# A change to a kernel

A Trainium2 kernel in Tile for eight cores. Each change is traced through the code before it is run; then its result is given, and at the end why.

## The inputs

From the reference program:

~~~python
kernel_name = 'mk_sandwich_d1_jaxref_r8_5be1b3'
~~~

The reference program's inputs, by name, type and shape, before any split over the cores:

~~~text
L0_attn_hidden_states: bfloat16 [2, 2048, 256]
L0_attn_ln_w: bfloat16 [256]
L0_attn_ln_b: bfloat16 [256]
L0_attn_W_in: bfloat16 [256, 1288]
L0_attn_dt_bias: bfloat16 [8]
L0_attn_A_log: bfloat16 [8]
L0_attn_D: bfloat16 [8]
L0_attn_norm_w: bfloat16 [512]
L0_attn_W_out: bfloat16 [512, 256]
L0_attn_fc1_w: bfloat16 [256, 1024]
L0_attn_fc1_b: bfloat16 [1024]
L0_attn_fc2_w: bfloat16 [1024, 256]
L0_attn_fc2_b: bfloat16 [256]
L0_ffn_gate_w: bfloat16 [8, 256]
L0_ffn_w1: bfloat16 [8, 176, 256]
L0_ffn_w2: bfloat16 [8, 176, 256]
L0_ffn_w3: bfloat16 [8, 256, 176]
L0_ffn_sw1: bfloat16 [352, 256]
L0_ffn_sw2: bfloat16 [352, 256]
L0_ffn_sw3: bfloat16 [256, 352]
~~~

## The kernel

This version passes the check below.

~~~python
import numpy as np
import ml_dtypes
import concourse.bass as bass
import concourse.tile as tile
from concourse import mybir
from concourse.libnrt import (
    TRN2_NUM_CORES_PER_NODE,
    PhysicalAddress,
    get_dma_mask_from_physical,
    logical_to_physical_core_id,
)
from concourse.kernels.custom_comms.operand import DstId, remote_transfer
F32 = mybir.dt.float32
BF = mybir.dt.bfloat16
U32 = mybir.dt.uint32
ALU = mybir.AluOpType
ACT = mybir.ActivationFunctionType
AX = mybir.AxisListType
GROUPS = [list(range(8))]
EPS = 1e-5
A8 = ("core_a", "core_b", "hbm")
def input_shard_spec():
    return {
        "L0_attn_hidden_states": ("core_a", ("core_b", "hbm"), None),
        "L0_ffn_w1": (A8, None, None),
        "L0_ffn_w2": (A8, None, None),
        "L0_ffn_w3": (None, A8, None),
        "L0_ffn_sw1": (A8, None),
        "L0_ffn_sw2": (A8, None),
        "L0_ffn_sw3": (A8, None),
    }
def _route(slot):
    phys = [logical_to_physical_core_id(lg, slot, trn_type="TRN2") for lg in range(TRN2_NUM_CORES_PER_NODE)]
    res = {}
    for lg, ps in enumerate(phys):
        first = lg - lg % 8
        pd = phys[first]
        total = sum(bin(get_dma_mask_from_physical(q, pd)).count("1") for q in phys[first:first + 8])
        res[ps] = (lg % 8, pd, get_dma_mask_from_physical(ps, pd), total)
    return res
def _consts():
    k = np.arange(128)
    ident = np.eye(128)
    ones = np.ones((128, 128))
    maskneg = np.where(k[:, None] > k[None, :], -30000.0, 0.0)
    sel_c = np.zeros((128, 8))
    sel_n = np.zeros((128, 8))
    for r in range(24):
        sel_c[r, r % 8] = 1.0
        sel_n[r, r % 8] = -1.0
        sel_n[24 + r, r % 8] = 1.0
    sel_e = np.zeros((128, 4, 2, 64))
    for i in range(4):
        for gg in range(2):
            sel_e[:, i, gg, :] = sel_c[:, gg * 4 + i][:, None]
    cb = np.concatenate([ident, ones, sel_c, sel_n, sel_e.reshape(128, 512), maskneg], axis=1).astype(ml_dtypes.bfloat16)
    tri_u = (k[:, None] <= k[None, :]).astype(np.float32)
    tri_s = (k[:, None] > k[None, :]).astype(np.float32)
    cf = np.concatenate([tri_u, tri_s, np.ones((128, 128), np.float32)], axis=1).astype(np.float32)
    tab = np.zeros((8, 128, 6), np.float32)
    for me in range(8):
        for j in range(3):
            tab[me, :, j] = 1.0 if j < me % 4 else 0.0
            tab[me, :, 3 + j] = 0.0 if j < me % 4 else 1.0
    return cb, cf, tab
def kernel(tc, ins, outs):
    nc = tc.nc
    g = {k[3:].replace("attn_", "").replace("ffn_", ""): v for k, v in ins.items()}
    out = outs[0]
    cb_np, cf_np, tab_np = _consts()
    cb_d = nc.inline_tensor(cb_np, name="cb_d")
    cf_d = nc.inline_tensor(cf_np, name="cf_d")
    tab_d = nc.inline_tensor(tab_np, name="tab_d")
    ENG = mybir.EngineType
    def mm(o, l, r, start, stop):
        return nc.tensor.matmul(o, lhsT=l, rhs=r, start=start, stop=stop)
    def drain(*gens):
        gens = [(iter(x[0]), x[1]) if isinstance(x, tuple) else (iter(x), 1) for x in gens]
        while gens:
            for x in list(gens):
                for _ in range(x[1]):
                    if next(x[0], "end") == "end":
                        gens.remove(x)
                        break
    V, S, P = nc.vector, nc.scalar, nc.gpsimd
    with tc.sbuf_pool(name="w", bufs=1) as wp, tc.sbuf_pool(name="a", bufs=1) as ap, \
            tc.sbuf_pool(name="r", bufs=3) as rp, tc.psum_pool(name="ps", bufs=6) as pp, \
            tc.psum_pool(name="pacc", bufs=2) as pap, \
            tc.manual_schedule(engines={ENG.PE, ENG.Activation, ENG.DVE, ENG.Pool}):
        def ps(shape, dt=F32):
            return pp.tile(shape, dt, name="ps", tag="ps")
        def acc(shape=[128, 2, 256]):
            return pap.tile(shape, F32, name="acc", tag="acc")
        S.preload_act_table_set("natural_log_exp_and_others")
        x = ap.tile([128, 4, 256], BF, name="x")
        nc.sync.dma_start(out=x[:], in_=g["hidden_states"].rearrange("b (c p) d -> p (b c) d", p=128))
        cb = wp.tile([128, 912], BF, name="cb")
        nc.scalar.dma_start(out=cb[:], in_=cb_d[:, :])
        wv = g["W_in"].rearrange("(k p) n -> p k n", p=128)
        lnv = wp.tile([4, 128], BF, name="lnv")
        nc.sync.dma_start(out=lnv[0:2, :], in_=g["ln_w"].rearrange("(k p) -> k p", p=128))
        nc.sync.dma_start(out=lnv[2:4, :], in_=g["ln_b"].rearrange("(k p) -> k p", p=128))
        win = wp.tile([128, 2, 776], BF, name="win")
        nc.sync.dma_start(out=win[:], in_=wv[:, :, 512:1288])
        rowt = wp.tile([1, 280], BF, name="rowt")
        nc.sync.dma_start(out=rowt[0:1, 0:8], in_=g["dt_bias"][:].unsqueeze(0))
        nc.sync.dma_start(out=rowt[0:1, 8:16], in_=g["A_log"][:].unsqueeze(0))
        cf = wp.tile([128, 384], F32, name="cf")
        nc.sync.dma_start(out=cf[:], in_=cf_d[:, :])
        w3r = wp.tile([32, 8, 220], BF, name="w3r")
        nc.sync.dma_start(out=w3r[:, :, 0:176], in_=g["w3"].rearrange("e c i -> c e i"))
        nc.sync.dma_start(out=w3r[:, :, 176:220], in_=g["sw3"].rearrange("c (r j) -> c r j", r=8))
        wr = wp.tile([110, 2, 2, 256], BF, name="wr")
        for m, (wn, sn) in enumerate((("w1", "sw1"), ("w2", "sw2"))):
            nc.sync.dma_start(out=wr[:, m, 0, :], in_=g[wn][0, 0:110, :])
            nc.sync.dma_start(out=wr[0:66, m, 1, :], in_=g[wn][0, 110:176, :])
            nc.sync.dma_start(out=wr[66:110, m, 1, :], in_=g[sn][:, :])
        wzr = wp.tile([128, 2, 512], BF, name="wzr")
        nc.sync.dma_start(out=wzr[:], in_=wv[:, :, 0:512])
        nc.sync.dma_start(out=rowt[0:1, 16:24], in_=g["D"][:].unsqueeze(0))
        nc.sync.dma_start(out=rowt[0:1, 24:280], in_=g["fc2_b"][:].unsqueeze(0))
        vec = wp.tile([12, 128], BF, name="vec")
        nc.sync.dma_start(out=vec[0:8, :], in_=g["fc1_b"].rearrange("(k p) -> k p", p=128))
        nw = g["norm_w"].rearrange("(g i p) -> i g p", g=2, i=4)
        nc.sync.dma_start(out=vec[8:12, :].rearrange("i (g p) -> i g p", g=2), in_=nw)
        gwr = wp.tile([8, 256], BF, name="gwr")
        nc.sync.dma_start(out=gwr[:], in_=g["gate_w"][:, :])
        fc1 = wp.tile([128, 2, 1024], BF, name="fc1")
        nc.sync.dma_start(out=fc1[:], in_=g["fc1_w"].rearrange("(k p) n -> p k n", p=128))
        tab = wp.tile([128, 6], F32, name="tab")
        pid = nc.sync.partition_id()
        nc.sync.dma_start(out=tab[:], in_=tab_d[bass.ds(pid, 1), :, :].rearrange("o p f -> p (o f)"))
        fc2 = wp.tile([128, 8, 256], BF, name="fc2")
        nc.sync.dma_start(out=fc2[:], in_=g["fc2_w"].rearrange("(k p) n -> p k n", p=128))
        wo = wp.tile([128, 4, 256], BF, name="wo")
        for gg in range(2):
            nc.sync.dma_start(out=wo[64 * gg:64 * gg + 64, :, :],
                              in_=g["W_out"].rearrange("(g i p) n -> g p i n", g=2, i=4)[gg])
        ident = cb[:, 0:128]
        ones_bf = cb[:, 128:256]
        sel_c = cb[:, 256:264]
        sel_n = cb[:, 264:272]
        sel_e = cb[:, 272:784].rearrange("p (i q) -> p i q", i=4)
        maskneg = cb[:, 784:912]
        tri_u, tri_s, ones_f = cf[:, 0:128], cf[:, 128:256], cf[:, 256:384]
        wm = wp.tile([128, 512], BF, name="wm")
        V.memset(wm[:], 0.0)
        wps0 = ps([128, 512])
        for _ in range(9):
            mm(wps0[:], wm[:, 0:128], wm[:], True, True)
        epst = wp.tile([128, 2], F32, name="epst")
        P.memset(epst[:, 0:1], EPS)
        P.memset(epst[:, 1:2], EPS * EPS)
        mhalf = wp.tile([128, 2], F32, name="mhalf")
        P.memset(mhalf[:], -0.5)
        spl = ap.tile([128, 4, 128], BF, name="spl")
        P.memset(spl[:], 0.0)
        bt = ap.tile([128, 512], BF, name="bt")
        wsend = wp.tile([128, 16, 88], BF, name="wsend")
        P.memset(wsend[:, 12:16, :], 0.0)
        w3p = wp.tile([32, 14, 8, 16], BF, name="w3p")
        P.memset(w3p[:, 13], 0.0)
        iot = wp.tile([128, 8], F32, name="iot")
        P.iota(iot[:], pattern=[[1, 8]], base=0, channel_multiplier=0, allow_small_or_imprecise_dtypes=True)
        sbd = ap.tile([128, 4, 4, 128], BF, name="sbd")
        P.memset(sbd[:], 0.0)
        lcw = ap.tile([128, 3, 4], F32, name="lcw")
        P.memset(lcw[:], 1.0)
        def pw(dst):
            P.tensor_tensor(out=dst, in0=dst, in1=mhalf[:, 0:dst.shape[-1]], op=ALU.pow)
        vpid = V.partition_id()
        base = (vpid // 4) * 4
        st = ap.tile([128, 4, 6], F32, name="st0")
        mv = ap.tile([128, 4, 2], F32, name="mv0")
        rs = ap.tile([128, 4, 3], F32, name="rs0")
        xh = ap.tile([128, 4, 256], BF, name="xh")
        hsT = ap.tile([128, 2, 512], BF, name="hsT")
        vps = ps([128, 16], BF)
        nc.tensor.transpose(vps[:, 0:4], lnv[:], cb[0:4, 0:4])
        vecs = wp.tile([128, 16], F32, name="vecs")
        for a in range(2):
            cs = slice(2 * a, 2 * a + 2)
            for c in (2 * a, 2 * a + 1):
                V.bn_stats(out=st[:, c, :], in_=x[:, c, :])
            for c in (2 * a, 2 * a + 1):
                V.bn_aggr(out=mv[:, c, :], in_=st[:, c, :])
            S.activation(out=rs[:, cs, 1], in_=mv[:, cs, 1], func=ACT.Ln, scale=1.0 + EPS, bias=epst[:, 1:2])
            S.activation(out=rs[:, cs, 1], in_=rs[:, cs, 1], func=ACT.Exp, scale=-0.5)
        S.activation(out=rs[:, :, 0], in_=mv[:, :, 1], func=ACT.Ln, bias=epst[:, 0:1])
        S.activation(out=rs[:, :, 0], in_=rs[:, :, 0], func=ACT.Exp, scale=-0.5)
        V.tensor_copy(out=vecs[:, 0:4], in_=vps[:, 0:4])
        tps = [[ps([128, 256], BF) for _ in range(2)] for _ in range(2)]
        for a in range(2):
            for c in (2 * a, 2 * a + 1):
                V.tensor_scalar(out=xh[:, c, :], in0=x[:, c, :], scalar1=mv[:, c, 0:1], scalar2=rs[:, c, 1:2],
                                op0=ALU.subtract, op1=ALU.mult)
        for a in range(2):
            for c in (2 * a, 2 * a + 1):
                for k in range(2):
                    nc.tensor.transpose(tps[a][k][:, (c % 2) * 128:(c % 2) * 128 + 128], xh[:, c, k * 128:(k + 1) * 128], ident)
            ta = slice(a * 256, a * 256 + 256)
            V.tensor_scalar(out=hsT[:, 0, ta], in0=tps[a][0][:], scalar1=vecs[:, 0:1], scalar2=vecs[:, 2:3],
                            op0=ALU.mult, op1=ALU.add)
            S.activation(out=hsT[:, 1, ta], in_=tps[a][1][:], func=ACT.Identity, scale=vecs[:, 1:2], bias=vecs[:, 3:4])
        wc = wp.tile([128, 2, 4, 2, 64], BF, name="wc")
        wz = wp.tile([128, 2, 4, 2, 64], BF, name="wz")
        for k in range(2):
            P.tensor_copy(out=wc[:, k], in_=win[:, k, 256:768].rearrange("p (g i n) -> p i g n", g=2, i=4))
        P.tensor_copy(out=w3p[:, 0:13], in_=w3r[:, :, 0:208].rearrange("c e (b j) -> c b e j", j=16))
        P.tensor_copy(out=w3p[:, 13, :, 0:12], in_=w3r[:, :, 208:220])
        rps = ps([128, 40])
        mm(rps[:, 0:8], ones_bf[0:1, :], rowt[:, 8:16], True, True)
        negA = wp.tile([128, 8], F32, name="negA")
        s1 = ap.tile([128, 4, 256], F32, name="s1")
        def res0(c):
            V.tensor_scalar(out=s1[:, c, :], in0=x[:, c, :], scalar1=mv[:, c, 0:1], scalar2=rs[:, c, 0:1],
                            op0=ALU.subtract, op1=ALU.mult)
        dtps = ps([128, 4, 8])
        mm(dtps[:], ones_bf[0:1, :], rowt[:, 0:8].unsqueeze(1).to_broadcast([1, 4, 8]), True, False)
        for c in range(4):
            for k in range(2):
                mm(dtps[:, c, :], hsT[:, k, c * 128:(c + 1) * 128], win[:, k, 768:776], False, c == 3 and k == 1)
        dts = ap.tile([128, 8, 32], F32, name="dts")
        def d4(i):
            return dts[:, i, :].rearrange("p (c h) -> p c h", c=4)
        xt = ap.tile([128, 4, 256], BF, name="xt")
        spv = spl[:, :, 0:24].rearrange("p c (j h) -> p j c h", j=3)
        spd = spl[:, :, 24:48].rearrange("p c (j h) -> p j c h", j=3)
        rem = ap.tile([128, 4, 8], F32, name="rem")
        remd = ap.tile([128, 4, 8], F32, name="remd")
        nb = ap.tile([128, 4, 8], F32, name="nb")
        dv, dn, du, dw, dl, dd, da, dln = range(8)
        CT = ap.tile([128, 4, 512], BF, name="CT")
        S.activation(out=d4(dn), in_=dtps[:], func=ACT.Abs)
        S.activation(out=dts[:, du, :], in_=dts[:, dn, :], func=ACT.Exp, scale=-1.0)
        S.activation(out=dts[:, dl, :], in_=dts[:, du, :], func=ACT.Ln, bias=1.0)
        S.activation(out=negA[:], in_=rps[:, 0:8], func=ACT.Exp)
        for c in range(4):
            res0(c)
        V.tensor_scalar(out=dts[:, dw, :], in0=dts[:, du, :], scalar1=1.0, scalar2=-1.0, op0=ALU.add, op1=ALU.add)
        V.tensor_sub(out=dts[:, dw, :], in0=dts[:, du, :], in1=dts[:, dw, :])
        V.scalar_tensor_tensor(out=d4(dw), in0=dtps[:], scalar=0.0, in1=d4(dw), op0=ALU.max, op1=ALU.add)
        V.tensor_add(out=dts[:, dd, :], in0=dts[:, dw, :], in1=dts[:, dl, :])
        V.scalar_tensor_tensor(out=d4(da), in0=d4(dd), scalar=-1.0, in1=negA[:].unsqueeze(1).to_broadcast([128, 4, 8]), op0=ALU.mult, op1=ALU.mult)
        V.tensor_scalar(out=dts[:, dn, :], in0=dts[:, dd, :], scalar1=2.0 ** -60, scalar2=None, op0=ALU.max)
        V.tensor_scalar(out=dts[:, da, :], in0=dts[:, da, :], scalar1=-110.0, scalar2=None, op0=ALU.max)
        tp_ = {}
        for c in range(4):
            tp_[c] = ps([128, 256])
            for k in range(2):
                mm(tp_[c][:], hsT[:, k, c * 128:(c + 1) * 128], win[:, k, 0:256], k == 0, k == 1)
            if c < 2:
                S.copy(out=xt[:, c, :], in_=tp_[c][:])
        S.activation(out=dts[:, dln, :], in_=dts[:, dn, :], func=ACT.Ln)
        for c in (2, 3):
            S.copy(out=xt[:, c, :], in_=tp_[c][:])
        V.tensor_tensor(out=d4(dln), in0=d4(dln), in1=dtps[:], op=ALU.min)
        V.tensor_copy(out=spd[:, 0], in_=d4(dln))
        V.tensor_sub(out=remd[:], in0=d4(dln), in1=spd[:, 0])
        V.tensor_copy(out=spd[:, 1], in_=remd[:])
        V.tensor_sub(out=spd[:, 2], in0=remd[:], in1=spd[:, 1])
        cps_ = {}
        def ctp(i):
            cps_[i] = ps([128, 512])
            for k in range(2):
                mm(cps_[i][:], wc[:, k, i].rearrange("p g n -> p (g n)"), hsT[:, k, :], k == 0, k == 1)
        def cte(i):
            S.copy(out=CT[:, i, :], in_=cps_[i][:])
        cps = ps([128, 3, 32])
        bp = ps([128, 512])
        for k in range(2):
            mm(bp[:], win[:, k, 128:256], hsT[:, k, :], k == 0, k == 1)
        S.copy(out=bt[:], in_=bp[:])
        ctp(0)
        mm(cps[:, 0, :], tri_u, dts[:, da, :], True, True)
        mm(cps[:, 1, :], tri_s, dts[:, da, :], True, True)
        mm(cps[:, 2, :], ones_f, dts[:, da, :], True, True)
        cte(0)
        ctp(1)
        ctp(2)
        c4 = cps[:, 0, :].rearrange("p (c h) -> p c h", c=4)
        V.tensor_copy(out=spv[:, 0], in_=c4)
        V.tensor_sub(out=rem[:], in0=c4, in1=spv[:, 0])
        V.tensor_sub(out=spv[:, 1], in0=c4, in1=spv[:, 0])
        wst = ap.tile([128, 32], F32, name="wst")
        V.tensor_tensor(out=wst[:], in0=cps[:, 1, :], in1=dts[:, dln, :], op=ALU.add)
        V.tensor_sub(out=spv[:, 2], in0=rem[:], in1=spv[:, 1])
        V.tensor_tensor(out=nb[:], in0=d4(dln), in1=c4, op=ALU.subtract)
        S.activation(out=wst[:], in_=wst[:], func=ACT.Exp)
        totg = ap.tile([128, 4, 4], F32, name="totg")
        for gg in range(2):
            V.tensor_copy(out=totg[64 * gg:64 * gg + 64, :, :],
                          in_=cps[64 * gg:64 * gg + 64, 2, :].rearrange("p (c h) -> p c h", c=4)[:, :, gg * 4:gg * 4 + 4])
        stp = ps([128, 512], BF)
        for c in range(4):
            nc.tensor.transpose(stp[:, c * 128:(c + 1) * 128], spl[:, c, :], ident)
        T = ap.tile([128, 512], BF, name="T")
        V.tensor_copy(out=T[:], in_=stp[:])
        ctp(3)
        edec = ap.tile([128, 4, 4], F32, name="edec")
        cte(1)
        S.activation(out=edec[:], in_=totg[:], func=ACT.Exp)
        cte(2)
        cte(3)
        msg = ap.tile([128, 260], F32, name="msg")
        xw = ap.tile([128, 4, 8, 64], BF, name="xw")
        for c in range(4):
            (V if c % 2 else P).tensor_tensor(
                out=xw[:, c].rearrange("p (g i) q -> p g i q", g=2),
                in0=xt[:, c, 0:128].rearrange("p (g q) -> p g q", g=2).unsqueeze(2).to_broadcast([128, 2, 4, 64]),
                in1=wst[:, c * 8:c * 8 + 8].rearrange("p (g i) -> p g i", g=2).unsqueeze(3).to_broadcast([128, 2, 4, 64]),
                op=ALU.mult)
        epre = ap.tile([128, 4, 4], F32, name="epre")
        V.tensor_copy(out=epre[:, 0, :], in_=edec[:, 0, :])
        for c in range(1, 4):
            V.tensor_mul(out=epre[:, c, :] if c < 3 else msg[:, 256:260], in0=epre[:, c - 1, :], in1=edec[:, c, :])
        TS = ap.tile([128, 3, 4, 64], F32, name="TS")
        tmpS = ap.tile([128, 4, 64], F32, name="tmpS")
        def gen_st():
            for c in range(4):
                sp = ps([128, 4, 64])
                for gg in range(2):
                    mm(sp[64 * gg:64 * gg + 64], xt[:, c, 128 + gg * 64:192 + gg * 64], xw[:, c, gg * 4:gg * 4 + 4, :], True, True)
                dst = TS[:, c] if c < 3 else msg[:, 0:256].rearrange("p (i q) -> p i q", i=4)
                if c == 0:
                    V.tensor_copy(out=dst, in_=sp[:])
                else:
                    V.tensor_tensor(out=dst, in0=tmpS[:], in1=sp[:], op=ALU.add)
                if c < 3:
                    V.tensor_tensor(out=tmpS[:], in0=TS[:, c], in1=edec[:, c + 1, :].unsqueeze(2).to_broadcast([128, 4, 64]), op=ALU.mult)
                yield
        M = ap.tile([128, 4, 2, 512], BF, name="M")
        def gen_M(crange):
            for c in crange:
                tcs = slice(c * 128, c * 128 + 128)
                Ls = []
                for gg in range(2):
                    dp = acc([128, 4, 128])
                    mm(dp[:], ident, maskneg.unsqueeze(1).to_broadcast([128, 4, 128]), True, False)
                    if gg == 1:
                        mm(dp[:], T[:, tcs], sel_n[:, gg * 4:gg * 4 + 4].unsqueeze(2).to_broadcast([128, 4, 128]), False, False)
                    for i in range(4):
                        mm(dp[:, i, :], sel_c[:, gg * 4 + i:gg * 4 + i + 1].to_broadcast([128, 128]), T[:, tcs], False, i == 3)
                    L = rp.tile([128, 4, 128], BF, name="L")
                    if gg == 1:
                        S.activation(out=L[:], in_=dp[:], func=ACT.Exp)
                    else:
                        for i in range(4):
                            h = gg * 4 + i
                            S.activation(out=L[:, i, :], in_=dp[:, i, :], func=ACT.Exp, bias=nb[:, c, h:h + 1])
                    Ls.append(L)
                    if gg == 0:
                        yield
                gps_ = [ps([128, 4, 128]) for _ in range(2)]
                for gg in range(2):
                    hs_ = slice(64 * gg, 64 * gg + 64)
                    mm(gps_[gg][:], bt[hs_, tcs], CT[hs_, :, tcs], True, True)
                for gg in range(2):
                    V.tensor_tensor(out=M[:, c, gg, :].rearrange("p (i t) -> p i t", i=4), in0=gps_[gg][:], in1=Ls[gg][:], op=ALU.mult)
                yield
        CE = ap.tile([128, 4, 512], BF, name="CE")
        def gen_CE():
            for i in range(4):
                ep = ps([128, 512])
                mm(ep[:], sel_e[:, i, :], T[:], True, True)
                E_ = rp.tile([128, 512], BF, name="E_")
                S.activation(out=E_[:], in_=ep[:], func=ACT.Exp)
                V.tensor_tensor(out=CE[:, i, :], in0=CT[:, i, :], in1=E_[:], op=ALU.mult)
                yield
        W = wp.tile([128, 8, 1408], BF, name="W")
        gwT = wp.tile([128, 2, 8], BF, name="gwT")
        Dd = wp.tile([128, 8, 128], BF, name="Dd")
        rowb = wp.tile([128, 264], F32, name="rowb")
        def gen_W():
            wps = ps([128, 4, 220], BF)
            for m in range(2):
                for k in range(2):
                    for hh in range(2):
                        nc.tensor.transpose(wps[:, m * 2 + k, hh * 110:hh * 110 + 110], wr[:, m, hh, k * 128:k * 128 + 128],
                                            cb[0:110, 0:110])
            wsu = wsend[:, :, 0:56].rearrange("p j (q b) -> p q j b", q=4)
            for q in range(4):
                S.copy(out=wsu[:, q, :, 0:13], in_=wps[:, q, 0:208].rearrange("p (b j) -> p j b", j=16))
                if q % 2:
                    yield
            S.copy(out=wsu[:, :, 0:12, 13], in_=wps[:, :, 208:220])
            w3ps = ps([128, 14, 32], BF)
            for b in range(14):
                nc.tensor.transpose(w3ps[:, b, :], w3p[:, b].rearrange("c e j -> c (e j)"), cb[0:32, 0:32])
            S.copy(out=wsend[:, 0:14, 56:88], in_=w3ps[:])
            yield
            gps = ps([128, 2, 8], BF)
            for k in range(2):
                nc.tensor.transpose(gps[:, k, :], gwr[:, k * 128:k * 128 + 128], cb[0:8, 0:8])
            S.copy(out=gwT[:], in_=gps[:])
            yield
        smsg = ap.tile([128, 8, 260], F32, name="smsg")
        prod = ap.tile([128, 3, 4, 64], F32, name="prod")
        Siv = ap.tile([128, 4, 64], F32, name="Si")
        def gen_si():
            eg = smsg[:, bass.ds(base, 3), 256:260]
            gf = ap.tile([128, 3, 4], F32, name="gf")
            u_, v_ = (tab[:, 3 * q:3 * q + 3].unsqueeze(2).to_broadcast([128, 3, 4]) for q in range(2))
            V.tensor_tensor(out=gf[:], in0=eg, in1=u_, op=ALU.mult)
            V.tensor_tensor(out=gf[:], in0=gf[:], in1=v_, op=ALU.add)
            yield
            V.tensor_tensor(out=lcw[:, 0], in0=gf[:, 1], in1=gf[:, 2], op=ALU.mult)
            V.tensor_copy(out=lcw[:, 1], in_=gf[:, 2])
            V.tensor_tensor(out=lcw[:], in0=lcw[:], in1=u_, op=ALU.mult)
            yield
            V.tensor_tensor(out=prod[:], in0=smsg[:, bass.ds(base, 3), 0:256].rearrange("p j (i q) -> p j i q", i=4),
                            in1=lcw[:].unsqueeze(3).to_broadcast([128, 3, 4, 64]), op=ALU.mult)
            yield
            V.tensor_add(out=prod[:, 0], in0=prod[:, 0], in1=prod[:, 1])
            yield
            V.tensor_add(out=Siv[:], in0=prod[:, 0], in1=prod[:, 2])
            yield
            for c in range(4):
                eng = V if c < 2 else P
                if c == 0:
                    for gg in range(2):
                        hs_ = slice(64 * gg, 64 * gg + 64)
                        V.tensor_copy(out=sbd[hs_, 0, :, gg * 64:gg * 64 + 64], in_=Siv[hs_])
                else:
                    t2 = rp.tile([128, 4, 64], F32, name="t2")
                    eng.tensor_tensor(out=t2[:], in0=Siv[:], in1=epre[:, c - 1, :].unsqueeze(2).to_broadcast([128, 4, 64]), op=ALU.mult)
                    for gg in range(2):
                        hs_ = slice(64 * gg, 64 * gg + 64)
                        eng.tensor_tensor(out=sbd[hs_, c, :, gg * 64:gg * 64 + 64], in0=t2[hs_], in1=TS[hs_, c - 1], op=ALU.add)
            yield
        gM, gC, gS, gW = gen_M(range(4)), gen_CE(), gen_st(), gen_W()
        for k in range(2):
            P.tensor_copy(out=wz[:, k], in_=wzr[:, k].rearrange("p (g i n) -> p i g n", g=2, i=4))
        next(gM)
        next(gS)
        next(gS)
        next(gW)
        next(gM)
        next(gS)
        next(gS)
        with tc.collective(replica_groups=GROUPS, shared_outs=[smsg[:]], sems=1, stream="st") as cc:
            (recv,) = cc.sems
            cc.remote_dma_broadcast_einops(smsg[:], msg[:], remote_sem=recv, repeat="R p f -> S p R f")
            cc.wait_inc(recv, 16, acquire=[smsg[:]])
        next(gW)
        next(gM)
        rb = ps([128, 264])
        mm(rb[:], ones_bf[0:1, :], rowt[:, 16:280], True, True)
        S.copy(out=rowb[:], in_=rb[:])
        P.tensor_tensor(out=Dd[:], in0=ident.unsqueeze(1).to_broadcast([128, 8, 128]),
                        in1=rowb[:, 0:8].unsqueeze(2).to_broadcast([128, 8, 128]), op=ALU.mult)
        P.tensor_tensor(out=s1[:], in0=s1[:], in1=rowb[:, 8:264].unsqueeze(1).to_broadcast([128, 4, 256]), op=ALU.add)
        next(gW)
        next(gM)
        next(gW)
        next(gM)
        vps2 = ps([128, 12], BF)
        nc.tensor.transpose(vps2[:], vec[:], cb[0:12, 0:12])
        V.tensor_copy(out=vecs[:, 4:16], in_=vps2[:])
        for i in range(4):
            P.tensor_scalar(out=wo[:, i, :], in0=wo[:, i, :], scalar1=vecs[:, 12 + i:13 + i], scalar2=None, op0=ALU.mult)
        drain(gW)
        with tc.collective(replica_groups=GROUPS, shared_outs=[W[:]], sems=1, stream="w") as cc:
            (recv,) = cc.sems
            cc.remote_dma_broadcast_einops(W[:], wsend[:].rearrange("p j f -> p (j f)"), remote_sem=recv, repeat="R p f -> S p R f")
            cc.wait_inc(recv, 16, acquire=[W[:]])
        next(gM)
        next(gC)
        gsi = gen_si()
        next(gM)
        next(gC)
        next(gsi)
        next(gM)
        next(gsi)
        next(gC)
        next(gsi)
        drain(gC, gM)
        S.preload_act_table_set("gelu_apprx_tanh_and_others")
        zs = ap.tile([128, 4, 512], BF, name="zs")
        def gen_z():
            for i in range(4):
                zp = ps([128, 512])
                for k in range(2):
                    mm(zp[:], wz[:, k, i].rearrange("p g n -> p (g n)"), hsT[:, k, :], k == 0, k == 1)
                th = rp.tile([128, 512], F32, name="th")
                S.activation(out=th[:], in_=zp[:], func=ACT.Tanh, scale=0.5)
                V.scalar_tensor_tensor(out=zs[:, i, :], in0=th[:], scalar=1.0, in1=zp[:], op0=ALU.add, op1=ALU.mult)
                yield
        hT = ap.tile([128, 8, 512], BF, name="hT")
        yg = ap.tile([128, 4, 512], BF, name="yg")
        sq = ap.tile([128, 4, 512], BF, name="sq")
        rq = ap.tile([128, 4], F32, name="rq")
        x1 = ap.tile([128, 4, 256], F32, name="x1")
        mr = ap.tile([128, 4], F32, name="mr")
        xn1 = ap.tile([128, 4, 256], BF, name="xn1")
        xT = ap.tile([128, 2, 512], BF, name="xT")
        st_ = [ap.tile([128, 4, 6], F32, name=f"st{n}") for n in (1, 2, 3)]
        mv_ = [ap.tile([128, 4, 2], F32, name=f"mv{n}") for n in (1, 2, 3)]
        r_ = [ap.tile([128, 4], F32, name=f"r{n}") for n in (1, 2, 3)]
        cB = ap.tile([128, 512], BF, name="cB")
        def half(t):
            return slice(t * 256, t * 256 + 256), range(2 * t, 2 * t + 2), slice(2 * t, 2 * t + 2)
        def gen_fc1(t):
            ts, cr, cs = half(t)
            for j in range(8):
                hp = ps([128, 256])
                for k in range(2):
                    mm(hp[:], fc1[:, k, j * 128:j * 128 + 128], hsT[:, k, ts], k == 0, k == 1)
                S.activation(out=hT[:, j, ts], in_=hp[:], func=ACT.Gelu_apprx_tanh, bias=vecs[:, 4 + j:5 + j])
                yield
        def gen_fc2(t):
            ts, cr, cs = half(t)
            macc = acc()
            for j in range(8):
                for c in range(2):
                    mm(macc[:, c, :], hT[:, j, t * 256 + c * 128:t * 256 + c * 128 + 128], fc2[:, j, :], j == 0 and c == 0, j == 7 and c == 1)
                if j % 2:
                    yield
            V.tensor_tensor(out=s1[:, cs, :], in0=s1[:, cs, :], in1=macc[:], op=ALU.add)
        yps = {}
        def y_mm1(t):
            for c in half(t)[1]:
                yps[c] = ps([128, 4, 128])
                for lhs in range(2):
                    for gg in range(2):
                        r_m = Dd[:, gg * 4:gg * 4 + 4, :] if lhs == 0 else M[:, c, gg, :].rearrange("p (i t) -> p i t", i=4)
                        mm(yps[c][64 * gg:64 * gg + 64], xt[:, c, gg * 64:gg * 64 + 64], r_m, lhs == 0, False)
        def y_mm2(t):
            for c in half(t)[1]:
                tcs = slice(c * 128, c * 128 + 128)
                for i in range(4):
                    mm(yps[c][:, i, :], sbd[:, c, i, :], CE[:, i, tcs], False, i == 3)
        def y_ev(*chunks):
            for c in chunks:
                tcs = slice(c * 128, c * 128 + 128)
                V.scalar_tensor_tensor(out=yg[:, :, tcs], in0=yps[c][:], scalar=0.5, in1=zs[:, :, tcs], op0=ALU.mult, op1=ALU.mult)
                S.activation(out=sq[:, :, tcs], in_=yg[:, :, tcs], func=ACT.Square)
        def gen_yout(t, res):
            ts, cr, cs = half(t)
            aacc = acc()
            for n, c in enumerate(cr):
                tcs = slice(c * 128, c * 128 + 128)
                for i in range(4):
                    mm(aacc[:, n, :], yg[:, i, tcs], wo[:, i, :], n == 0 and i == 0, n == 1 and i == 3)
                yield
            qp = ps([128, 2])
            for n, c in enumerate(cr):
                tcs = slice(c * 128, c * 128 + 128)
                for i in range(4):
                    mm(qp[:, n:n + 1], sq[:, i, tcs], ones_bf[:, 0:1], n == 0 and i == 0, n == 1 and i == 3)
            V.tensor_scalar(out=rq[:, cs], in0=qp[:], scalar1=1.0 / 512, scalar2=EPS, op0=ALU.mult, op1=ALU.add)
            for c in cr:
                pw(rq[:, c:c + 1])
            res.append(aacc)
        def gen_ln(t, aacc):
            ts, cr, cs = half(t)
            def stats(q, c, src):
                V.bn_stats(out=st_[q][:, c, :], in_=src[:, c, :])
            def rst(q, c):
                V.bn_aggr(out=mv_[q][:, c, :], in_=st_[q][:, c, :])
                V.tensor_scalar(out=r_[q][:, c:c + 1], in0=mv_[q][:, c, 1:2], scalar1=EPS, scalar2=None, op0=ALU.add)
                pw(r_[q][:, c:c + 1])
            def s1_(n):
                c = cr[n]
                V.scalar_tensor_tensor(out=s1[:, c, :], in0=aacc[:, n, :], scalar=rq[:, c:c + 1], in1=s1[:, c, :], op0=ALU.mult, op1=ALU.add)
            def x1_(n):
                c = cr[n]
                V.scalar_tensor_tensor(out=x1[:, c, :], in0=s1[:, c, :], scalar=r_[0][:, c:c + 1], in1=x[:, c, :], op0=ALU.mult, op1=ALU.add)
            c0, c1 = cr
            for q, f, src in ((0, s1_, s1), (1, x1_, x1)):
                f(0)
                stats(q, c0, src)
                f(1)
                rst(q, c0)
                yield
                stats(q, c1, src)
                rst(q, c1)
                if q == 0:
                    yield
            V.scalar_tensor_tensor(out=mr[:, cs], in0=mv_[0][:, cs, 0], scalar=-1.0, in1=r_[0][:, cs], op0=ALU.mult, op1=ALU.mult)
            yield
            for c in cr:
                V.tensor_scalar(out=xn1[:, c, :], in0=x1[:, c, :], scalar1=mv_[1][:, c, 0:1], scalar2=r_[1][:, c:c + 1], op0=ALU.subtract, op1=ALU.mult)
            yield
            tps = ps([128, 2, 256], BF)
            for n, c in enumerate(cr):
                for k in range(2):
                    nc.tensor.transpose(tps[:, k, n * 128:(n + 1) * 128], xn1[:, c, k * 128:(k + 1) * 128], ident)
            V.tensor_copy(out=xT[:, :, ts], in_=tps[:])
            yield
        def x1_fix(t):
            for c in half(t)[1]:
                P.tensor_scalar(out=x1[:, c, :], in0=x1[:, c, :], scalar1=mr[:, c:c + 1], scalar2=None, op0=ALU.add)
        def gen_gate(t):
            ts, cr, cs = half(t)
            lps = ps([128, 2, 8])
            for n, c in enumerate(cr):
                for k in range(2):
                    mm(lps[:, n, :], xT[:, k, c * 128:c * 128 + 128], gwT[:, k, :], k == 0, k == 1)
            lgt = lps
            mx = rp.tile([128, 2, 8], F32, name="mx")
            ix = rp.tile([128, 2, 8], U32, name="ix")
            for c in range(2):
                V.max(out=mx[:, c, :], in_=lgt[:, c, :])
            pe = rp.tile([128, 2, 8], F32, name="pe")
            V.tensor_tensor(out=pe[:], in0=lgt[:], in1=mx[:, :, 0:1].to_broadcast([128, 2, 8]), op=ALU.subtract)
            S.activation(out=pe[:], in_=pe[:], func=ACT.Tanh, scale=0.5)
            yield
            for c in range(2):
                V.max_index(out=ix[:, c, :], in_max=mx[:, c, :], in_values=lgt[:, c, :])
            den = rp.tile([128, 2, 8], F32, name="den")
            ixf = rp.tile([128, 2, 2], F32, name="ixf")
            V.tensor_copy(out=ixf[:], in_=ix[:, :, 0:2])
            V.tensor_scalar(out=den[:], in0=pe[:], scalar1=-1.0, scalar2=1.0, op0=ALU.mult, op1=ALU.add)
            eq = rp.tile([128, 2, 2, 8], F32, name="eq")
            iob = iot[:].unsqueeze(1).to_broadcast([128, 2, 8])
            for q in range(2):
                V.tensor_tensor(out=eq[:, q], in0=iob, in1=ixf[:, :, q:q + 1].to_broadcast([128, 2, 8]), op=ALU.is_equal)
            V.reciprocal(out=den[:], in_=den[:])
            V.scalar_tensor_tensor(out=pe[:], in0=pe[:], scalar=1.0, in1=den[:], op0=ALU.add, op1=ALU.mult)
            V.tensor_tensor(out=eq[:, 0], in0=eq[:, 0], in1=eq[:, 1], op=ALU.add)
            sm = rp.tile([128, 2], F32, name="sm")
            V.tensor_reduce(out=sm[:], in_=pe[:], axis=AX.X, op=ALU.add)
            V.tensor_tensor(out=pe[:], in0=pe[:], in1=eq[:, 0], op=ALU.mult)
            comb = rp.tile([128, 2, 8, 16], BF, name="comb")
            V.reciprocal(out=sm[:], in_=sm[:])
            V.tensor_tensor(out=comb[:], in0=pe[:].unsqueeze(3).to_broadcast([128, 2, 8, 16]),
                            in1=sm[:].unsqueeze(2).unsqueeze(3).to_broadcast([128, 2, 8, 16]), op=ALU.mult)
            yield
            cbp = ps([128, 256])
            for c in range(2):
                mm(cbp[:, c * 128:c * 128 + 128], comb[:, c].rearrange("p e j -> p (e j)"), ident, True, True)
            S.copy(out=cB[:, ts], in_=cbp[:])
            yield
        Wf = W[:].rearrange("p r (j f) -> p (r j) f", f=88)
        order = [11, 12, 13] + list(range(11))
        def gen_moe(cr, res):
            nt = 128 * len(cr)
            ts = slice(cr[0] * 128, cr[0] * 128 + nt)
            nb = 512 // nt
            if nb == 2:
                rounds = [order[i:i + nb] for i in range(0, 14, nb)]
            elif cr[0] == 2:
                rounds = [order[0:3], order[3:7], order[7:11], order[11:14]]
            else:
                rounds = [[0, 1, 2, 3], [4, 5, 6, 7], [11, 8, 9, 10], [12], [13]]
            R = len(rounds)
            facc = None
            slq = {}
            def down(bs, hh, first, last):
                for q, b in enumerate(bs):
                    for c in range(len(cr)):
                        mm(facc[:, c, :].rearrange("p (r j) -> p r j", r=8), hh[:, q, c * 128:c * 128 + 128],
                           W[:, :, b * 88 + 56:b * 88 + 88], first and q == 0 and c == 0,
                           last and q == len(bs) - 1 and c == len(cr) - 1)
            for n in range(R + 3):
                if n < R:
                    bs = rounds[n]
                    h1 = ps([128, len(bs), nt])
                    h2 = ps([128, len(bs), nt])
                    for m, h in enumerate((h1, h2)):
                        for q, b in enumerate(bs):
                            for k in range(2):
                                mm(h[:, q, :], Wf[:, :, m * 28 + k * 14 + b], xT[:, k, ts], k == 0, k == 1)
                    sl = rp.tile([128, nb, nt], BF, name="sl")
                    S.activation(out=sl[:, 0:len(bs)], in_=h1[:], func=ACT.Silu)
                    late = cr[0] == 3 and n >= 3
                    if not late:
                        hb = rp.tile([128, nb, nt], BF, name="hb")
                        S.copy(out=hb[:, 0:len(bs)], in_=h2[:])
                        h2 = hb[:, 0:len(bs)]
                    else:
                        h2 = h2[:]
                    yield
                if n >= 3:
                    if facc is None:
                        facc = acc()
                    down(slq[n - 3][0], slq[n - 3][1], n == 3, n == R + 2)
                if 1 <= n <= R:
                    bs_, sl_, h2_ = slq[n - 1]
                    hh = rp.tile([128, nb, nt], BF, name="hh")
                    V.tensor_tensor(out=hh[:, 0:len(bs_)], in0=h2_, in1=sl_[:, 0:len(bs_)], op=ALU.mult)
                    slq[n - 1] = (bs_, hh, None)
                if n == R + 2:
                    res.append(facc)
                yield
                if n < R:
                    q0 = sum(b >= 11 for b in bs)
                    if q0 < len(bs):
                        (P if nb == 2 and n != 3 else V).tensor_tensor(
                            out=sl[:, q0:len(bs)], in0=sl[:, q0:len(bs)],
                            in1=cB[:, ts].unsqueeze(1).to_broadcast([128, len(bs) - q0, nt]), op=ALU.mult)
                    slq[n] = (bs, sl, h2)
                    yield
        resb = ap.tile([128, 4, 256], BF, name="resb")
        y2 = ap.tile([128, 4, 256], F32, name="y2")
        nm = ap.tile([128, 4], F32, name="nm")
        ov = out[:, :, :].flatten_outer_dims().rearrange("(r c p) d -> p r c d", r=8, c=4)
        routes = [_route(0), _route(1)]
        n_arms = TRN2_NUM_CORES_PER_NODE * (1 if routes[0] == routes[1] else 4)
        def send(cs, nm):
            n_ = cs.stop - cs.start
            every = [ap.tile([128, 8, 256], BF, name=f"every{nm}_{n}") for n in range(n_)]
            with tc.collective(replica_groups=GROUPS, shared_outs=[e[:] for e in every], sems=n_, stream=f"o{nm}") as cc:
                for arm in tc.SwitchCoreId([ENG.Pool, ENG.SP], n=n_arms):
                    rank, pd, mask, total = routes[arm.node_id_4 & 1][arm.pa.phys]
                    pa = PhysicalAddress.from_phys(pd)
                    for n in range(n_):
                        cc.remote_dma_fused([remote_transfer(
                            dst_ids=[DstId(rid=pa.rid, pnc=pa.pnc)], dma_engine_mask=mask, remote_sem=cc.sems[n].sem,
                            src=resb[:, cs.start + n, :], dst=every[n][:, rank])])
                    if rank == 0:
                        for n in range(n_):
                            cc.wait_inc(cc.sems[n], total, acquire=[every[n][:]])
                            nc.sync.dma_start(out=ov[:, :, cs.start + n], in_=every[n][:])
        def gen_out(cr, facc):
            cs = slice(cr[0], cr[0] + len(cr))
            for n, c in enumerate(cr):
                V.bn_stats(out=st_[2][:, c, :], in_=facc[:, n, :])
                V.bn_aggr(out=mv_[2][:, c, :], in_=st_[2][:, c, :])
                V.tensor_scalar(out=r_[2][:, c:c + 1], in0=mv_[2][:, c, 1:2], scalar1=EPS, scalar2=None, op0=ALU.add)
                pw(r_[2][:, c:c + 1])
                if c < 3:
                    V.tensor_scalar(out=nm[:, c:c + 1], in0=mv_[2][:, c, 0:1], scalar1=-1.0, scalar2=None, op0=ALU.mult)
            yield
            for n, c in enumerate(cr):
                if c == 3:
                    V.tensor_scalar(out=y2[:, c, :], in0=facc[:, n, :], scalar1=mv_[2][:, c, 0:1], scalar2=None, op0=ALU.subtract)
                else:
                    S.activation(out=y2[:, c, :], in_=facc[:, n, :], func=ACT.Identity, bias=nm[:, c:c + 1])
            yield
            for n, c in enumerate(cr):
                V.scalar_tensor_tensor(out=resb[:, c, :], in0=y2[:, c, :], scalar=r_[2][:, c:c + 1], in1=x1[:, c, :], op0=ALU.mult, op1=ALU.add)
            yield
            send(cs, cr[0])
            yield
        def seq(*fs):
            for f in fs:
                r = f()
                if r is not None:
                    yield from r
        ry, rf = [], []
        f1A, f1B = gen_fc1(0), gen_fc1(1)
        y_mm1(0)
        drain(f1A)
        drain(gsi)
        drain(gen_z())
        y_mm2(0)
        y_ev(0, 1)
        drain(gen_fc2(0))
        drain(gen_yout(0, ry))
        drain(f1B)
        S.preload_act_table_set("silu_and_others")
        lnA = gen_ln(0, ry[0])
        y_mm1(1)
        y_mm2(1)
        next(lnA, None)
        next(lnA, None)
        next(lnA, None)
        y_ev(2)
        next(lnA, None)
        y_ev(3)
        next(lnA, None)
        drain(gen_fc2(1))
        drain(gen_yout(1, ry))
        next(lnA, None)
        gA, gB = gen_gate(0), gen_gate(1)
        lnB = gen_ln(1, ry[1])
        moe = gen_moe((0, 1), rf)
        moeB = gen_moe((2,), rf)
        def run(*gs):
            for x_ in gs:
                if callable(x_):
                    x_()
                else:
                    next(x_, None)
        m = moe
        run(gA, m, gA, m, m, m, gA, m, m, lnB, m, lnB, m, m, lnB, m, m, lnB, m, m, lnB, m, m, m, m, m, m, lnB, m, gB, m,
            moeB, m, gB, moeB, moeB, lambda: x1_fix(0), moeB, m, gB)
        drain(moe)
        o0 = gen_out((0, 1), rf[0])
        moeC = gen_moe((3,), rf)
        B, C = moeB, moeC
        run(B, o0, B, B, o0, B, B, B, B, o0, B, C, B, C, C, o0, lambda: x1_fix(1), C, B, B, C, C)
        drain(moeB)
        o1 = gen_out((2,), rf[1])
        run(o1, C, o1, C, C, C, C, o1, C, C, C, o1)
        drain(moeC)
        drain(gen_out((3,), rf[2]))
~~~

## The check

Each version is built for the chip and then run in the instruction-level simulator with its race detector on. The run must end, and the outputs must be finite and agree with the reference within bounds. A version can fail by a data race, a semaphore race, a deadlock, NaN or inf, wrong values, a read of memory that it has not written, or a refusal by the build. The simulator fills memory that was never written with NaN and refuses most reads of bytes that still belong to an earlier tile. Tile gives a tile its slot at its first write; tiles of one tag take their slots in the order in which the code first writes them, while other ready work may be reordered; a deadlock over slots is found when the kernel is built.

## Change 1, to the kernel above

~~~diff
--- before.py
+++ after.py
@@ -45,10 +45,10 @@
     maskneg = np.where(k[:, None] > k[None, :], -30000.0, 0.0)
     sel_c = np.zeros((128, 8))
     sel_n = np.zeros((128, 8))
-    for r in range(24):
-        sel_c[r, r % 8] = 1.0
-        sel_n[r, r % 8] = -1.0
-        sel_n[24 + r, r % 8] = 1.0
+    for r in list(range(24)) + list(range(64, 88)):
+        sel_c[r, (r % 64) % 8] = 1.0
+        sel_n[r, (r % 64) % 8] = -1.0
+        sel_n[24 + r, (r % 64) % 8] = 1.0
     sel_e = np.zeros((128, 4, 2, 64))
     for i in range(4):
         for gg in range(2):
@@ -153,7 +153,7 @@
         P.memset(epst[:, 1:2], EPS * EPS)
         mhalf = wp.tile([128, 2], F32, name="mhalf")
         P.memset(mhalf[:], -0.5)
-        spl = ap.tile([128, 4, 128], BF, name="spl")
+        spl = ap.tile([128, 4, 64], BF, name="spl")
         P.memset(spl[:], 0.0)
         bt = ap.tile([128, 512], BF, name="bt")
         wsend = wp.tile([128, 16, 88], BF, name="wsend")
@@ -228,7 +228,6 @@
         spd = spl[:, :, 24:48].rearrange("p c (j h) -> p j c h", j=3)
         rem = ap.tile([128, 4, 8], F32, name="rem")
         remd = ap.tile([128, 4, 8], F32, name="remd")
-        nb = ap.tile([128, 4, 8], F32, name="nb")
         dv, dn, du, dw, dl, dd, da, dln = range(8)
         CT = ap.tile([128, 4, 512], BF, name="CT")
         S.activation(out=d4(dn), in_=dtps[:], func=ACT.Abs)
@@ -285,7 +284,6 @@
         wst = ap.tile([128, 32], F32, name="wst")
         V.tensor_tensor(out=wst[:], in0=cps[:, 1, :], in1=dts[:, dln, :], op=ALU.add)
         V.tensor_sub(out=spv[:, 2], in0=rem[:], in1=spv[:, 1])
-        V.tensor_tensor(out=nb[:], in0=d4(dln), in1=c4, op=ALU.subtract)
         S.activation(out=wst[:], in_=wst[:], func=ACT.Exp)
         totg = ap.tile([128, 4, 4], F32, name="totg")
         for gg in range(2):
@@ -293,7 +291,8 @@
                           in_=cps[64 * gg:64 * gg + 64, 2, :].rearrange("p (c h) -> p c h", c=4)[:, :, gg * 4:gg * 4 + 4])
         stp = ps([128, 512], BF)
         for c in range(4):
-            nc.tensor.transpose(stp[:, c * 128:(c + 1) * 128], spl[:, c, :], ident)
+            for hf in range(2):
+                nc.tensor.transpose(stp[64 * hf:64 * hf + 64, c * 128:(c + 1) * 128], spl[:, c, :], ident)
         T = ap.tile([128, 512], BF, name="T")
         V.tensor_copy(out=T[:], in_=stp[:])
         ctp(3)
@@ -337,17 +336,15 @@
                 for gg in range(2):
                     dp = acc([128, 4, 128])
                     mm(dp[:], ident, maskneg.unsqueeze(1).to_broadcast([128, 4, 128]), True, False)
-                    if gg == 1:
-                        mm(dp[:], T[:, tcs], sel_n[:, gg * 4:gg * 4 + 4].unsqueeze(2).to_broadcast([128, 4, 128]), False, False)
+                    rt = [slice(0, 64), slice(64, 128)]
+                    for q in range(2):
+                        h = gg * 4 + 2 * q
+                        mm(dp[:, 2 * q:2 * q + 2, :], T[rt[q], tcs], sel_n[rt[q], h:h + 2].unsqueeze(2).to_broadcast([64, 2, 128]), False, False)
                     for i in range(4):
-                        mm(dp[:, i, :], sel_c[:, gg * 4 + i:gg * 4 + i + 1].to_broadcast([128, 128]), T[:, tcs], False, i == 3)
+                        h = gg * 4 + i
+                        mm(dp[:, i, :], sel_c[rt[i % 2], h:h + 1].to_broadcast([64, 128]), T[rt[i % 2], tcs], False, i == 3)
                     L = rp.tile([128, 4, 128], BF, name="L")
-                    if gg == 1:
-                        S.activation(out=L[:], in_=dp[:], func=ACT.Exp)
-                    else:
-                        for i in range(4):
-                            h = gg * 4 + i
-                            S.activation(out=L[:, i, :], in_=dp[:, i, :], func=ACT.Exp, bias=nb[:, c, h:h + 1])
+                    S.activation(out=L[:], in_=dp[:], func=ACT.Exp)
                     Ls.append(L)
                     if gg == 0:
                         yield
@@ -360,13 +357,15 @@
                 yield
         CE = ap.tile([128, 4, 512], BF, name="CE")
         def gen_CE():
-            for i in range(4):
-                ep = ps([128, 512])
-                mm(ep[:], sel_e[:, i, :], T[:], True, True)
-                E_ = rp.tile([128, 512], BF, name="E_")
-                S.activation(out=E_[:], in_=ep[:], func=ACT.Exp)
-                V.tensor_tensor(out=CE[:, i, :], in0=CT[:, i, :], in1=E_[:], op=ALU.mult)
-                yield
+            for i0 in (0, 2):
+                eps_ = [ps([128, 512]) for _ in range(2)]
+                for q in range(2):
+                    mm(eps_[q][:], sel_e[64 * q:64 * q + 64, i0 + q, :], T[64 * q:64 * q + 64, :], True, True)
+                for q in range(2):
+                    E_ = rp.tile([128, 512], BF, name="E_")
+                    S.activation(out=E_[:], in_=eps_[q][:], func=ACT.Exp)
+                    V.tensor_tensor(out=CE[:, i0 + q, :], in0=CT[:, i0 + q, :], in1=E_[:], op=ALU.mult)
+                    yield
         W = wp.tile([128, 8, 1408], BF, name="W")
         gwT = wp.tile([128, 2, 8], BF, name="gwT")
         Dd = wp.tile([128, 8, 128], BF, name="Dd")
~~~

### Trace

1. Hunks in diff order.
 - `_consts`: `sel_c` and `sel_n` gain rows 64-87 and 88-111, a copy of rows 0-47. `sel_e` inherits the copy.
 - `spl` shrinks to [128,4,64] bf16.
 - `nb` (the [128,4,8] tile) and the subtract that writes it go.
 - The `stp` transposes become two per chunk, into partitions 0-63 and 64-127.
 - `gen_M`: `dp` (tag "acc", [128,4,128] F32) now takes K=64 matmuls from two partition halves, and one Exp reads all of it for both `gg`.
 - `gen_CE`: pairs of "ps" tiles, with K=64 matmuls from the two halves.

2. Do the constants still express the same sums? For r=64, `(r % 64) % 8` is 0, so `sel_c[64,0]=1`, `sel_n[64,0]=-1`, `sel_n[88,0]=1`. For r=87 the column is 7, with `sel_n[111,7]=1`. Rows 0-23 and 24-47 are unchanged. Each 64-row half holds one full selector, and rows 48-63 and 112-127 are zero. The `cb` width stays at 912, so its slices hold.

3. Are all bytes of `spl` and `T` written? `P.memset(spl[:], 0.0)` covers the 64 columns. `spv` fills 0-23 and `spd` 24-47, both below 64. A transpose takes `spl[:, c, :]`, 128 partitions by 64, and gives 64 by 128. With hf=0 it lands in `stp[0:64, ...]`, with hf=1 in `stp[64:128, ...]`. For c=0 the columns are 0-127, for c=3 384-511.
 All 128 rows of `stp` are therefore written before `V.tensor_copy(out=T[:], in_=stp[:])`. Output partition 64 is a legal column-tile start. Both halves contract over all 128 input partitions, so they differ in column tile and not in row tile. Even counts at unit step keep the 2-byte pairs aligned. `T` rows 64-127 duplicate rows 0-63, as the new selectors expect.

4. Does any reader of `nb` remain? The only reader was the `bias=nb[:, c, h:h + 1]` activation, which is deleted. The `nb` inside `gen_moe` is a local integer, `nb = 512 // nt`. The removed subtract was a VectorE read of `cps` and waited on by that Exp alone; `rem`, `spv` and `totg` keep their own writers and readers.

5. Is the value of `dp` right, ordering aside? For gg=0, q=0: rows 0-63 of `T` against `sel_n[0:64, 0:2]` add dln minus the cumulative sum at source position s to columns 0-255. With q=1, rows 64-127 and `sel_n[64:128, 2:4]` do the same for columns 256-511. Then i=0 uses rows 0-63 on columns 0-127, i=1 rows 64-127 on 128-255, i=2 rows 0-63 on 256-383, i=3 rows 64-127 on 384-511. These add the cumulative sum at t.
 The mask matmul has start True and covers all 512 columns, setting their bits; later ones accumulate. Arithmetic agrees with the old bias form, up to the bf16 split of the terms that gg=1 already used.

6. Which banks do the matmuls of step 5 write? `dp` is 4*128*4 = 2048 bytes per partition, exactly one bank, over all four quadrants. The two operands of the q=0 matmul start at partition 0 with K=64; those of q=1 start at partition 64 with K=64. The row tile follows the operands' start partition, so these are two different row tiles of the array:
 `mm(dp[:, 2 * q:2 * q + 2, :], T[rt[q], tcs], sel_n[rt[q], h:h + 2]...)`.
 They are issued back to back on TensorE, with no intervening work of another engine.

7. Does anything keep these two apart? The Trainium skill's PSUM page states that different row tiles cannot access one PSUM bank at the same time, that the ISA does not restrict it, and that software must synchronise; two such writes of one tiling mode into one bank and quadrant raise a collision. Its TensorE page says matmuls in different row groups run concurrently, starting about 4 ns apart. Starting and ending in program order does not separate their streams: a 256-column stream lasts far longer than 4 ns.
 Tile gives two TensorE instructions queue order only, which does not cover row tiles. Disjoint columns do not help, since the conflict is by bank and quadrant.

8. Later trips of the same loop. q=1 (rows 64-127) is followed by i=0 (rows 0-63), then i=1 (64-127), i=2 (0-63), i=3 (64-127). Each neighbour pair alternates row tiles in the same bank. Worse, i=1 accumulates onto columns 128-255, which q=0 wrote from the other row tile. This happens for gg=0 and gg=1 and for c=0 through 3. The first is the very first `next(gM)`, c=0, gg=0.

9. Do the neighbouring row-tile uses show the same overlap? In the unchanged `gps_` code, `bt[hs_, tcs]` with gg=0 and 1 writes `gps_[0]` and `gps_[1]`, two separate tiles, hence two banks. In the new `gen_CE`, q=0 writes `eps_[0]` and q=1 `eps_[1]`, again separate banks. Those places are clear; only `dp` mixes row tiles in one bank.

10. Can `gen_CE` exhaust slots? A pair takes two of the six "ps" slots; the second is held across one yield. Between the first and second `next(gC)` the code runs one `next(gM)`, which adds at most two `gps_` tiles, each read by VectorE in that same step. At most four are held, and the second `eps_` waits only on Activation work already queued. `E_` has three buffers, with each consumed at once. Four yields remain, so the three `next(gC)` calls and the `drain` still match. `sel_e[64*q:..., i0+q]` with i0=2, q=1 is index 3, in bounds.

11. Weighing. Values, coverage, slots and operand shapes close. What stays open is the unordered pair of row tiles into the single bank of `dp`, present on every schedule since it lies in consecutive TensorE instructions. The forecast is that the check reports a PSUM bank conflict between the q=0 and q=1 matmuls of `gen_M` at c=0, gg=0. The remaining doubt is whether the detector follows row tiles within one engine.

Verdict before the run: it fails with a data race (chance of passing: 17 in 100).

### Result

The version failed with a data race.

~~~text
concourse.bass_interp.WorkerRaceCondition: Worker process crashed during simulation: 1 (exit code 1), 2 (exit code 1), 3 (exit code 1), 4 (exit code 1), 5 (exit code 1), 6 (exit code 1), 7 (exit code 1), 8 (exit code 1)
Worker 1 raised bass_rust.PsumBankConflict: PSUM bank conflict (core 0): PE WRITE(acc_364) and the earlier PE WRITE(acc_364) both use PSUM bank 6, partitions 0-31, and nothing orders them: the earlier instruction is PE instruction #115 and engine PE is only synchronized with PE instructions through #107. PSUM collision: two Tensor Engine matmuls from different row tiles (stationary operands at SBUF partitions 0 and 64, tiling mode 64x128) write the same PSUM bank quadrant (partitions 0-127 and 0-127) without ordering. The PE array runs different row tiles of one tiling mode concurrently; on tr [cut]
Prior Instruction I-366 :  PE Matmult out=[dt.float32@acc_364_set:[[512, 128], [1, 256]]] in=[dt.bfloat16@cb_114_set+264:[[912, 64], [1, 2], [0, 128]], dt.bfloat16@T_330_set:[[512, 64], [1, 128]]] start_tensor_calc=False stop_tensor_calc=False tile_size=(64, 128) tile_position=(0, 0) ldweights=False  layer=timed_kernel
Current Instruction I-367 :  PE Matmult out=[dt.float32@acc_364_set+256:[[512, 128], [1, 256]]] in=[dt.bfloat16@cb_114_set+58634:[[912, 64], [1, 2], [0, 128]], dt.bfloat16@T_330_set+32768:[[512, 64], [1, 128]]] start_tensor_calc=False stop_tensor_calc=False tile_size=(64, 128) tile_position=(64, 0) ldweights=False  layer=timed_kernel
Prior Instruction Traceback:
File "kernel.py", line 433, in kernel
next(gM)
File "kernel.py", line 342, in gen_M
mm(dp[:, 2 * q:2 * q + 2, :], T[rt[q], tcs], sel_n[rt[q], h:h + 2].unsqueeze(2).to_broadcast([64, 2, 128]), False, False)
File "kernel.py", line 76, in mm
return nc.tensor.matmul(o, lhsT=l, rhs=r, st
~~~

## Trying a fix

Steps 6 to 8 found it: I-366 and I-367 are the q=0 and q=1 matmuls, tile positions (0, 0) and (64, 0), both in `acc_364`, bank 6. A repair needs one bank per row tile, also for the `i` loop's matmuls.

~~~diff
--- before.py
+++ after.py
@@ -335,15 +335,18 @@
                 Ls = []
                 for gg in range(2):
-                    dp = acc([128, 4, 128])
-                    mm(dp[:], ident, maskneg.unsqueeze(1).to_broadcast([128, 4, 128]), True, False)
+                    dps = [acc([128, 2, 128]) for _ in range(2)]
+                    for q in range(2):
+                        mm(dps[q][:], ident, maskneg.unsqueeze(1).to_broadcast([128, 2, 128]), True, False)
                     rt = [slice(0, 64), slice(64, 128)]
                     for q in range(2):
                         h = gg * 4 + 2 * q
-                        mm(dp[:, 2 * q:2 * q + 2, :], T[rt[q], tcs], sel_n[rt[q], h:h + 2].unsqueeze(2).to_broadcast([64, 2, 128]), False, False)
-                    for i in range(4):
+                        mm(dps[q][:], T[rt[q], tcs], sel_n[rt[q], h:h + 2].unsqueeze(2).to_broadcast([64, 2, 128]), False, False)
+                    for i in (0, 2, 1, 3):
+                        q = i // 2
                         h = gg * 4 + i
-                        mm(dp[:, i, :], sel_c[rt[i % 2], h:h + 1].to_broadcast([64, 128]), T[rt[i % 2], tcs], False, i == 3)
+                        mm(dps[q][:, i % 2, :], sel_c[rt[q], h:h + 1].to_broadcast([64, 128]), T[rt[q], tcs], False, i % 2 == 1)
                     L = rp.tile([128, 4, 128], BF, name="L")
-                    S.activation(out=L[:], in_=dp[:], func=ACT.Exp)
+                    for q in range(2):
+                        S.activation(out=L[:, 2 * q:2 * q + 2, :], in_=dps[q][:], func=ACT.Exp)
                     Ls.append(L)
                     if gg == 0:
~~~

Each half-height row tile now writes only its own `acc` bank, and an Exp reads that bank before its slot is reused. The two `acc` slots are both held within one `gg`, but their Exps follow at once and depend on nothing later, so no slot deadlock is expected. Each tile gets its own starting mask and its own stop. The six `ps` banks are unchanged. A second fault in `gen_CE`, reached later, is the main doubt. Chance of passing: 85 in 100.

The patched version passed the check.

The pass confirms the bank split, the slots and `gen_CE`; it was not run on a chip. The patch cures the fault: each `dps[q]` takes K=64 matmuls from one row tile. But "A repair needs one bank per row tile" says too much, since a wait between row tiles would also order them. Against change 1, the patch adds one Exp and one mask matmul per `gg`, and one `gg` now fills both `acc` slots.

## Why change 1 failed

The deciding rule stands in the message and in the Trainium skill's PSUM page: different row tiles of one tiling mode may not write one bank quadrant unordered. Before the change every matmul into `dp` used all 128 rows, so there was one row tile and queue order sufficed. A chip is harmed: the page measured error 1004 at four or more columns per matmul, and the q matmuls write 256.

The trace in hindsight. Steps 6 and 7 decided it: one bank, operands at partitions 0 and 64, queue order only. Step 11's pair, c=0, gg=0, q=0 and q=1, is exactly the pair printed.

Step 10 is false in "waits only on Activation work already queued": the second `eps_` tile's Exp is traced only after the yield, in the following `next(gC)`. Its conclusion that slots suffice is borne out, since the patched version keeps that `gen_CE` and passed.

The first result settles step 11's doubt: the detector does follow row tiles within one engine. Step 9's claim that `gps_` and `eps_` are clear fits the patched version, where both stand.

To carry over. When a change spreads matmuls over partition halves, check that matmuls of one tiling mode whose operands start at different SBUF partitions never write the same PSUM bank quadrant without a wait or an explicit drain between them; disjoint columns do not separate them.
